# A change to a kernel

A Trainium2 kernel in raw Bass. Each change is traced through the code before it is run; then its result is given, and at the end why.

## The inputs

From the reference program:

~~~python
kernel_name = 'mk_perceiver_d2_seqx_r4_6a7776'
~~~

The reference program's inputs, by name, type and shape:

~~~text
x: float32 [16, 64, 256]
ctx_1024: float32 [16, 1024, 256]
L0_xattn_Wq: float32 [256, 16, 64]
L0_xattn_bq: float32 [16, 64]
L0_xattn_Wk: float32 [256, 16, 64]
L0_xattn_bk: float32 [16, 64]
L0_xattn_Wv: float32 [256, 16, 64]
L0_xattn_bv: float32 [16, 64]
L0_xattn_Wo: float32 [16, 64, 256]
L0_xattn_bo: float32 [256]
L0_attn_wq: float32 [256, 64]
L0_attn_bq: float32 [64]
L0_attn_wqc: float32 [64, 128]
L0_attn_bqc: float32 [128]
L0_attn_wqr: float32 [256, 128]
L0_attn_bqr: float32 [128]
L0_attn_wkv: float32 [256, 64]
L0_attn_bkv: float32 [64]
L0_attn_wkr: float32 [256, 128]
L0_attn_bkr: float32 [128]
L0_attn_wkc: float32 [64, 128]
L0_attn_bkc: float32 [128]
L0_attn_wv: float32 [64, 256]
L0_attn_bv: float32 [256]
L0_attn_wo: float32 [256, 256]
L0_attn_bo: float32 [256]
L0_ffn_theta: float32 [256, 256]
L0_ffn_phi: float32 [256, 256]
L0_ffn_theta_noise: float32 [256, 256]
L0_ffn_phi_noise: float32 [256, 256]
L1_xattn_gamma_x: float32 [256]
L1_xattn_beta_x: float32 [256]
L1_xattn_gamma_l: float32 [256]
L1_xattn_beta_l: float32 [256]
L1_xattn_Wq: float32 [256, 512]
L1_xattn_Wkv: float32 [256, 1024]
L1_xattn_Wo: float32 [512, 256]
L1_attn_Wq: float32 [256, 1024]
L1_attn_Wk: float32 [256, 1024]
L1_attn_Wv: float32 [256, 1024]
L1_attn_Wpost: float32 [1024, 256]
L1_ffn_Wr: float32 [256, 8]
L1_ffn_W1: float32 [8, 256, 1024]
L1_ffn_W2: float32 [8, 1024, 256]
~~~

## The kernel

This version passes the check below. Parts that the changes do not touch are left out, as marked.

~~~python
from contextlib import ExitStack
import numpy as np
import concourse.bass as bass
from concourse import mybir
F32 = mybir.dt.float32
BF16 = mybir.dt.bfloat16
F32R = mybir.dt.float32r
ACT = mybir.ActivationFunctionType
ALU = mybir.AluOpType
AX = mybir.AxisListType
P = 128
B, S, D = 16, 64, 256
T = B * S // P
BT = P // S
KD = D // P
CTX = 1024
KC = CTX // P
BANK = 512
PIECE = CTX // 4
# ... lines 20 to 23 left out
M4, M5 = 4, 8
KEYS = CTX + S
# ... lines 26 to 31 left out
        self.sem, self.n = sem, 0
    def next(self):
        self.n += 1
        return self.n
# ... lines 36 to 48 left out
def semaphores(nc, ctx, k):
    def signal(name):
        return ctx.enter_context(nc.semaphore(name))
# ... lines 52 to 58 left out
    k.own_dve, k.own_pool, k.var_ready, k.sd_ready = (
        signal(n) for n in ("own_dve", "own_pool", "var_ready", "sd_ready"))
    k.p_lT, k.p_q, k.p1_proj, k.p1_qbk, k.p1_S, k.p1_T, k.p1_PV, k.p1_OB, k.p1_out = (
        signal(n) for n in ("p_lT", "p_q", "p1_proj", "p1_qbk", "p1_S", "p1_T", "p1_PV", "p1_OB", "p1_out"))
    k.v1_xs, k.v1_xT, k.v1_q, k.v1_qlow, k.v1_qbk, k.v1_nb, k.v1_P, k.v1_PTlow, k.v1_u, k.v1_at, k.v1_y, k.v1_x, \
        k.v1_stats = (signal("v1_" + n) for n in ("xs", "xT", "q", "qlow", "qbk", "nb", "P", "PTlow", "u", "at", "y",
                                                  "x", "stats"))
    k.a1_qhigh, k.a1_exp, k.a1_PThigh = (signal("a1_" + n) for n in ("qhigh", "exp", "PThigh"))
    k.g_cT, k.g1_rows, k.v1_bias = signal("g_cT"), signal("g1_rows"), signal("v1_bias")
    k.v_xs, k.p_xT, k.v_xT = signal("v_xs"), signal("p_xT"), signal("v_xT")
    k.p2_c, k.p2_r, k.p2_v, k.p2_S, k.p2_T, k.p2_o, k.p2_oT, k.p2_out = (
        signal("p2_" + n) for n in ("c", "r", "v", "S", "T", "o", "oT", "out"))
    k.v2_mask, k.v2_rot, k.v2_v, k.v2_sub, k.v2_smT, k.v2_o, k.v2_oT, k.v2_x = (
        signal("v2_" + n) for n in ("mask", "rot", "v", "sub", "smT", "o", "oT", "x"))
    k.a2_c, k.a2_cc, k.a2_qk, k.a2_exp, k.a2_smT = (signal("a2_" + n) for n in ("c", "cc", "qk", "exp", "smT"))
    k.g2_km = signal("g2_km")
    k.v3_angle, k.a3_trig, k.p3_mm, k.a3_sq, k.v3_sum, k.a3_root, k.v3_x = (
        signal(n) for n in ("v3_angle", "a3_trig", "p3_mm", "a3_sq", "v3_sum", "a3_root", "v3_x"))
    k.d_g4, k.g4_made, k.g5_zero, k.v4_var, k.a4_sd, k.v4_rows = (
# ... lines 78 to 85 stand in the diff
    k.v4_lat = signal("v4_lat")
    k.v5_var, k.a5_sd, k.v5_xs, k.v5_xT, k.v5_v, k.v5_sub, k.v5_P, k.v5_smT, k.v5_x = (
        signal("v5_" + n) for n in ("var", "sd", "xs", "xT", "v", "sub", "P", "smT", "x"))
    k.p5_xT, k.p5_qkv, k.p5_S, k.p5_T, k.p5_o, k.p5_out = (
        signal("p5_" + n) for n in ("xT", "qkv", "S", "T", "o", "out"))
    k.a5_qkv, k.a5_exp, k.a5_smT, k.a5_gelu = (signal("a5_" + n) for n in ("qkv", "exp", "smT", "gelu"))
    k.v6_logit, k.v6_pick, k.v6_slots, k.v6_xe, k.v6_h, k.v6_y, k.v6_x = (
        signal("v6_" + n) for n in ("logit", "pick", "slots", "xe", "h", "y", "x"))
    k.p6_logit, k.p6_route, k.p6_xe, k.p6_H, k.p6_Y, k.p6_out = (
        signal("p6_" + n) for n in ("logit", "route", "xe", "H", "Y", "out"))
    k.a6_xe, k.a6_h, k.a6_high = (signal("a6_" + n) for n in ("xe", "h", "high"))
def storage(nc, ctx, k):
    def sb(name, shape, stack=ctx, dt=F32):
        return stack.enter_context(nc.sbuf_tensor(name, shape, dt))
# ... lines 100 to 103 left out
    k.banks = [ctx.enter_context(nc.psum_tensor(f"bank{n}", [P, 2 * BANK], F32)) for n in range(4)]
# ... lines 105 to 108 left out
    k.ident, k.ones = sb("ident", [P, P]), sb("ones", [P, P])
# ... lines 110 to 120 left out
    k.bq1, k.bk1, k.bv1 = (sb(n, [P, M1]) for n in ("bq1", "bk1", "bv1"))
    k.bo1 = sb("bo1", [P, D])
    k.mask, k.ident16 = sb("mask", [P, S], dt=BF16), sb("ident16", [P, P], dt=BF16)
    k.mean_c, k.rstd_c = sb("mean_c", [P, B * KC]), sb("rstd_c", [P, B * KC])
    with ExitStack() as tmp:
# ... lines 126 to 132 stand in the diff
        k.w_qkv2, k.b_qkv2 = sb("w_qkv2", [P, KD, P], tmp), sb("b_qkv2", [P, 1], tmp)
        k.w_c2, k.w_r2 = sb("w_c2", [P, 2, P], tmp), sb("w_r2", [P, 4, KD, P], tmp)
        k.b_c2, k.b_r2 = sb("b_c2", [P, 2], tmp), sb("b_r2", [P, 4], tmp)
        k.w_v2, k.b_v2 = sb("w_v2", [P, D], tmp), sb("b_v2", [P, D], tmp)
        k.w_o2, k.b_o2 = sb("w_o2", [P, KD, D], tmp), sb("b_o2", [P, D], tmp)
# ... lines 138 to 196 left out
    sb("weights4", [P, 4 * KD * M4 * P])
    k.w_v4, k.rope4, k.gb4 = sb("w_v4", [P, KD, M4 * P]), sb("rope4", [P, 2, CTX]), sb("gb4", [P, 4, D])
    k.w_o4 = sb("w_o4", [P, M4, D])
# ... lines 200 to 202 left out
    k.ctx_buf = [sb("ctx_buf0", [P, KC, D])]
    k.kl4, k.attn4 = sb("kl4", [P, M4, BT, S]), sb("attn4", [P, M4, P])
    k.ctx_buf.append(sb("ctx_buf1", [P, KC, D]))
    k.kcs4 = sb("kcs4", [P, 2, CTX])
    k.Wo5_last = k.kcs4[:, :, :].rearrange("p u c -> p (u c)").rearrange("p (m d) -> p m d", m=M5)
    with ExitStack() as tmp:
        k.xT4, k.lat4 = sb("xT4", [P, KD, P], tmp), two("lat4", [P, BT, D], tmp)
# ... lines 210 to 217 stand in the diff
        [k.big[:, 4096 * n:4096 * n + 2048].rearrange("p (k f) -> p k f", k=KD) for n in range(2)]
    k.w2_ring = [k.ctx_buf[0][:, :, :], k.ctx_buf[1][:, :, :]] + \
        [k.big[:, 4096 * n + 2048:4096 * n + 4096].rearrange("p (f d) -> p f d", d=D) for n in range(2)]
def bank(k, n):
    return k.banks[n // 2][:, (n % 2) * BANK:(n % 2 + 1) * BANK]
def sync_program(sp, k, g, out):
# ... lines 224 to 238 left out
    sp.dma_start(k.bo1[:, :], everywhere("L0_xattn_bo")).then_inc(k.d_w1, 16)
# ... lines 240 to 245 left out
    sp.dma_start(k.b_qkv2[0:DC, :], g["L0_attn_bq"].unsqueeze(1)).then_inc(k.d_w2, 16)
    sp.dma_start(k.b_qkv2[DC:2 * DC, :], g["L0_attn_bkv"].unsqueeze(1)).then_inc(k.d_w2, 16)
# ... lines 248 to 251 left out
    for n, (w, v) in enumerate((("L0_attn_wqr", "L0_attn_bqr"), ("L0_attn_wkr", "L0_attn_bkr"))):
        bc = g[("L0_attn_bqc", "L0_attn_bkc")[n]]
        sp.dma_start(k.b_c2[:, n:n + 1], bc.unsqueeze(1)).then_inc(k.d_w2, 16)
        sp.dma_start(k.w_r2[:, 2 * n, :, :], rows(w)).then_inc(k.d_w2, 16)
        sp.dma_start(k.b_r2[:, 2 * n:2 * n + 1], g[v].unsqueeze(1)).then_inc(k.d_w2, 16)
        for h in range(2):
            to, fro = slice(h * HF, (h + 1) * HF), slice((1 - h) * HF, (2 - h) * HF)
            sp.dma_start(k.w_r2[:, 2 * n + 1, :, to], rows(w)[:, :, fro]).then_inc(k.d_w2, 16)
            sp.dma_start(k.b_r2[to, 2 * n + 1:2 * n + 2], g[v][fro].unsqueeze(1)).then_inc(k.d_w2, 16)
# ... lines 261 to 272 left out
    sp.dma_start(k.beta4[:, :], g["beta4"]).then_inc(k.d_w4, 16)
# ... lines 274 to 277 left out
    def pieces4(b, pieces):
        for n in pieces:
            at = 4 * b + n
            if at >= 2:
                sp.wait_ge(k.g4_normed, at - 1)
            sp.dma_start(k.row4[at % 2], stats_flat[:, at * PIECE:(at + 1) * PIECE].partition_broadcast(P)
                         ).then_inc(k.d_row[at % 2], 16)
# ... lines 285 to 291 left out
    sp.dma_start(k.w_k4[:, :, :], rows("L1_xattn_Wkv")[:, :, 0:M4 * P]).then_inc(k.d_g4, 16)
    sp.dma_start(k.gamma4[:, :], g["gamma4"]).then_inc(k.d_g4, 16)
    sp.dma_start(k.w_q4[:, :, :], rows("L1_xattn_Wq")).then_inc(k.d_w4, 16)
    sp.wait_ge(k.v4_stats, 2)
# ... lines 296 to 302 left out
    sp.dma_start(k.w_v4[:, :, :], rows("L1_xattn_Wkv")[:, :, M4 * P:2 * M4 * P]).then_inc(k.d_w4, 16)
# ... lines 304 to 315 left out
    for t in range(T):
# ... lines 317 to 319 left out
        if t:
            sp.wait_ge(k.p4_A, 8 * t)
# ... lines 322 to 332 left out
        if t < T - 1:
            pieces4(2 * t + 2, range(2, 4))
            sp.wait_ge(k.p4_A, 8 * t + 4)
# ... lines 336 to 339 left out
    sp.wait_ge(k.g4_normed, 4 * B)
    sp.wait_ge(k.d_w5, 16 * 2 * T)
    sp.dma_start(k.Wq5_last, rows("L1_attn_Wq")).then_inc(k.d_w5, 16)
    sp.wait_ge(k.p4_S, 8 * T)
    sp.wait_ge(k.d_w5, 16 * (2 * T + 1))
    sp.dma_start(k.Wo5_last, Wo5_rows).then_inc(k.d_w5, 16)
    sp.wait_ge(k.p4_K, 16 * T)
# ... lines 347 to 351 left out
    sp.wait_ge(k.p4_A, 4 * B)
# ... lines 353 to 365 left out
def pool_program(pool, k):
    own = Own(k.own_pool)
    pool.memset(k.ones[:, :], 1.0).then_inc(own.sem, 1)
    own.next()
    pool.memset(k.ident[:, :], 0.0).then_inc(own.sem, 1)
# ... lines 371 to 375 left out
    def split(raw, high, low, part, cols):
        src = raw[:, part, cols]
        one = k.ones[:, 0:1].unsqueeze(2).broadcast_to(list(src.shape))
        pool.tensor_tensor(high[:, part, cols], src, one, ALU.mult).then_inc(own.sem, 1)
# ... lines 380 to 383 left out
        for kk in range(KD):
# ... lines 385 to 387 left out
    def rows(b, half):
# ... lines 389 to 391 left out
        for c in (4 * half, 4 * half + 2):
            split(k.ctx_raw[b % 2], *k.ctx_hl[b % 2], slice(c, c + 2),
                  slice(0, D)).then_inc(k.g1_rows, 1)
# ... lines 395 to 422 left out
    def columns_normed4(b):
        pool.wait_ge(k.d_ctxT[b % 2], 16 * (B // 2 + b // 2 + 1))
        for n in range(4):
            row, at = k.row4[n % 2], k.stage4[:, :, n * PIECE:(n + 1) * PIECE]
            pool.wait_ge(k.d_row[n % 2], 16 * (2 * b + n // 2 + 2 - n % 2))
            pool.tensor_tensor(at, at, row[:, 0:1, :].broadcast_to([P, KD, PIECE]), ALU.subtract).then_inc(own.sem, 1)
            pool.wait_ge(own.sem, own.next())
            pool.tensor_tensor(at, at, row[:, 1:2, :].broadcast_to([P, KD, PIECE]),
                               ALU.mult).then_inc(k.g4_normed, 1)
    def columns_low4(b):
        for hf in range(2):
            cols = slice(hf * BANK, (hf + 1) * BANK)
            for kk in range(KD):
                pool.wait_ge(k.a4_cT, 4 * b + 2 * hf + kk + 1)
# ... lines 437 to 442 left out
    for u in range(2):
        pool.memset(k.lat4[u][S:P, :, :], 0.0).then_inc(k.g4_made, 1)
        pool.wait_ge(k.g4_made, 2 * u + 1)
        pool.memset(k.probT4[u][S:P, KC, :], 0.0).then_inc(k.g4_made, 1)
# ... lines 447 to 468 left out
def scalar_program(act, k, g):
# ... lines 470 to 479 left out
    QP, TP = bank(k, 6), (bank(k, 4), bank(k, 5))
    def query_high(q):
# ... lines 482 to 484 left out
        act.activation(k.qp1[q % 2][0][:, :, :], QP.rearrange("p (k n) -> p k n", k=KD),
                       ACT.Copy).then_inc(k.a1_qhigh, 1)
    def exponentials(q, pr):
# ... lines 488 to 490 left out
        act.activation(k.prob1[pr][:, :], k.banks[pr][:, :], ACT.Exp, bias=k.nb1[pr][:, 0:1], scale=SCALE1,
                       accum_out=k.rs1[pr][:, 0:1]).then_inc(k.a1_exp, 1)
    def transposed_high(q, pr):
        for hf in range(2):
# ... lines 495 to 497 left out
            act.activation(k.probT1[0][:, hf * 4:(hf + 1) * 4, pr * P:(pr + 1) * P],
                           TP[hf].rearrange("p (c q) -> p c q", c=4), ACT.Copy).then_inc(k.a1_PThigh, 1)
# ... lines 500 to 503 left out
    def compressed(t, ps):
        act.wait_ge(k.p2_c, t + 1)
        act.activation(k.c2[:, :], ps[:, 0:P], ACT.Gelu, bias=k.b_qkv2[:, 0:1]).then_inc(k.a2_c, 1)
    def queries_keys(t, ps):
# ... lines 508 to 511 left out
        act.activation(k.kT2[:, 0, :], ps[:, P:2 * P], ACT.Gelu,
                       bias=k.b_c2[:, 1:2]).then_inc(k.a2_cc, 1)
# ... lines 514 to 516 left out
    def exponentials2(t):
        act.wait_ge(k.v2_sub, t + 1)
        act.activation(k.sm2[:, :, :], k.sm2[:, :, :], ACT.Exp, scale=1.0 / 4.0).then_inc(k.a2_exp, 1)
    def weights2(t):
        act.wait_ge(k.p2_T, 2 * t + 2)
        act.activation(k.smT2[:, 4:8, :], TP[1].rearrange("p (j q) -> p j q", j=4), ACT.Copy).then_inc(k.a2_smT, 1)
# ... lines 523 to 574 left out
    SPS, MISC, U = k.banks[1], bank(k, 6), bank(k, 7)
    def context_columns(b):
        for hf in range(2):
            cols = slice(hf * BANK, (hf + 1) * BANK)
            act.wait_ge(k.g4_normed, 4 * b + 2 * hf + 2)
            if b:
                act.wait_ge(k.p4_K, 8 * b - 1 + hf)
            else:
                act.wait_ge(k.p1_PV, 4 * B)
            for kk in range(KD):
                act.activation(k.ctxT_hl4[0][:, kk, cols], k.stage4[:, kk, cols], ACT.Copy).then_inc(k.a4_cT, 1)
    def turned_queries(t, ps):
        act.wait_ge(k.v4_q, 2 * t + 2)
        for h in range(2):
            for u in range(2):
                at, to = h * S + (1 - u) * 32, h * S + u * 32
                m = act.activation(k.q_bd4[to:to + 32, 1, :, :, h * S:(h + 1) * S],
                                   ps[at:at + 32, :].rearrange("p (m b q) -> p m b q", m=M4, b=BT), ACT.Copy,
                                   scale=1.0 - 2.0 * u)
        m.then_inc(k.a4_qkl, 1)
    def latent_keys(t, ps):
        act.wait_ge(k.p4_kl, t + 1)
        act.activation(k.kl4[:, :, :, :], ps.rearrange("p (m b q) -> p m b q", m=M4, b=BT),
                       ACT.Copy).then_inc(k.a4_qkl, 1)
    def exponentials4(q):
        p = q % 2
# ... lines 601 to 622 stand in the diff
        act.activation(k.sd[:, first:t + 1], k.sd[:, first:t + 1], ACT.Sqrt).then_inc(k.a5_sd, 1)
    def queries5(t, ps=TP):
        qz = k.qz5[:, :, :].rearrange("p m (b x) -> p m b x", x=S)[:, :, 0:3:2, :]
        act.wait_ge(k.g5_zero, 3)
        act.wait_ge(k.p5_qkv, 3 * t + 1)
        for hf in range(2):
            m = act.activation(qz[:, 4 * hf:4 * hf + 4, :, :], ps[hf].rearrange("p (m b x) -> p m b x", m=4, b=BT),
                               ACT.Copy)
        m.then_inc(k.a5_qkv, 1)
    def keys5(t, ps=TP):
# ... lines 633 to 648 left out
    def exponentials5(t):
        act.wait_ge(k.v5_sub, t + 1)
        act.activation(k.sm5[:, :, :, :], k.sm5[:, :, :, :], ACT.Exp, scale=1.0 / 8.0).then_inc(k.a5_exp, 1)
    def transposed5(t, ps=TP):
        act.wait_ge(k.p5_T, 2 * t + 2)
        act.activation(k.smT5[:, 4:8, :], ps[1].rearrange("p (m q) -> p m q", m=4), ACT.Copy).then_inc(k.a5_smT, 1)
    def averages5(t, ps=TP):
# ... lines 656 to 709 left out
    def high6(t):
        act.wait_ge(k.v_xs, 16 + t + 1)
        act.activation(k.xn_hl[0][:, t, :], k.xn[:, t, :], ACT.Copy).then_inc(k.a6_high, 1)
# ... lines 713 to 731 left out
    for kk in range(KD):
        act.wait_ge(k.p6_xe, 2 + kk + 1)
        act.activation(k.xe[:, kk, BANK:2 * BANK], bank(k, 4 + 2 * kk + 1), ACT.Copy).then_inc(k.a6_xe, 1)
    act.wait_ge(k.v6_pick, 2)
    act.activation(k.soft6[:, :, :], k.logit[:, :, :], ACT.Exp).then_inc(k.a6_high, 1)
# ... lines 737 to 743 left out
    for n in range(E):
# ... lines 745 to 747 left out
        act.activation(k.ye_hl[0][:, n, :], bank(k, 4 + n % 2)[:, 0:D], ACT.Copy).then_inc(k.a6_high, 1)
def vector_program(dve, k):
    own = Own(k.own_dve)
    TP = bank(k, 4), bank(k, 5)
# ... lines 752 to 755 left out
    QP, U = bank(k, 6), bank(k, 7)
# ... lines 757 to 768 left out
    def queries(t):
# ... lines 770 to 773 left out
        for half in range(2):
            dve.wait_ge(k.p_q, 2 * t + half + 1)
            for h in range(2):
                r = slice(h * S, (h + 1) * S)
                ps = TP[half][r, :].rearrange("p (m b q) -> p m b q", m=4, b=BT)
                bias = k.bq1[r, half * 4:(half + 1) * 4].unsqueeze(2).unsqueeze(3).broadcast_to([S, 4, BT, S])
                dve.tensor_tensor(k.q_bd1[r, half * 4:(half + 1) * 4, :, r], ps, bias, ALU.add).then_inc(k.v1_q, 1)
# ... lines 781 to 785 left out
    def bias_weights():
        for kk in range(KD):
            dve.tensor_tensor(k.prob1[kk][:, :], k.Wq1[:, kk, :], k.bk_row1, ALU.mult).then_inc(own.sem, 1)
# ... lines 789 to 791 left out
        for kk in range(KD):
# ... lines 793 to 802 left out
        ps = QP[0:S, 0:2 * BT * M1].rearrange("p (b m h) -> p b m h", b=BT, h=2)
# ... lines 804 to 811 left out
    def peak(q, pr):
        dve.wait_ge(k.p1_S, 2 * q + pr + 1)
        dve.tensor_reduce(k.mx1[pr][:, :], k.banks[pr][:, :], AX.X, ALU.max).then_inc(own.sem, 1)
# ... lines 815 to 818 left out
        dve.tensor_scalar(k.nb1[pr][:, :], k.mx1[pr][:, :], qbk, -SCALE1, ALU.add, ALU.mult).then_inc(own.sem, 1)
# ... lines 820 to 822 left out
    def weights(q, pr):
        dve.wait_ge(k.a1_exp, 2 * q + pr + 1)
        dve.reciprocal(k.ri1[pr][:, :], k.rs1[pr][:, :]).then_inc(own.sem, 1)
        dve.wait_ge(own.sem, own.next())
        dve.tensor_scalar(k.prob1[pr][:, :], k.prob1[pr][:, :], k.ri1[pr][:, 0:1], None, ALU.mult).then_inc(k.v1_P, 1)
    def transposed_low(q, pr):
        for hf in range(2):
            dve.wait_ge(k.a1_PThigh, 2 * (2 * q + pr) + hf + 1)
            at = (slice(0, P), slice(hf * 4, (hf + 1) * 4), slice(pr * P, (pr + 1) * P))
            dve.tensor_tensor(k.probT1[1][at], TP[hf].rearrange("p (c q) -> p c q", c=4), k.probT1[0][at],
                              ALU.subtract).then_inc(k.v1_PTlow, 1)
    def averaged(q):
# ... lines 835 to 837 left out
        dve.tensor_copy(k.u1[:, :, :], U.rearrange("p (k n) -> p k n", k=KD)).then_inc(k.v1_u, 1)
    def values(q):
# ... lines 840 to 843 left out
        bias = k.bv1[:, 2 * s:2 * s + 2].unsqueeze(2).broadcast_to([P, 2, S])
        dve.tensor_tensor(k.attn1[:, 2 * s:2 * s + 2, b * S:(b + 1) * S],
                          U[:, 0:2 * S].rearrange("p (r n) -> p r n", r=2), bias, ALU.add).then_inc(k.v1_at, 1)
# ... lines 847 to 863 left out
    def rows_normed(dst, t, which):
        dve.wait_ge(k.sd_ready, 2 + 2 * t + which)
        dve.reciprocal(k.rstd[:, t:t + 1], k.sd[:, t:t + 1]).then_inc(own.sem, 1)
        dve.wait_ge(own.sem, own.next())
        normed(dst, k.x, t).then_inc(k.v_xs, 1)
    def outputs(t):
        dve.wait_ge(k.p1_out, t + 1)
        dve.tensor_tensor(k.y1[:, :], U[:, 0:D], k.bo1[:, :], ALU.add).then_inc(k.v1_y, 1)
# ... lines 872 to 897 left out
    def masks():
        dve.wait_ge(k.ident_ready, 1)
        dve.tensor_copy(k.ident16[:, :], k.ident[:, :]).then_inc(own.sem, 1)
# ... lines 901 to 907 left out
    def rotated(t, ps):
        dve.wait_ge(k.p2_r, t + 1)
        for r in range(4):
            dve.scalar_tensor_tensor(k.t2[:, r, :], ps[:, r * P:(r + 1) * P], k.b_r2[:, r:r + 1],
                                     k.rope2[:, r % 2, :], ALU.add, ALU.mult).then_inc(own.sem, 1)
# ... lines 913 to 916 left out
    def values2(t, ps):
        dve.wait_ge(k.a2_cc, t + 1)
        dve.wait_ge(k.zeroed, 5)
        for h in range(2):
            for b in range(BT):
                rows = slice(b * S, (b + 1) * S)
                v, bias = (a.rearrange("p (j h e) -> p j h e", j=8, h=2)[:, :, h, :]
# ... lines 924 to 926 left out
    def peak2(t):
        ps = k.banks[2][:, :].rearrange("p (h k) -> p h k", h=H2)
        dve.wait_ge(k.p2_S, t + 1)
        dve.tensor_reduce(k.top2[:, :], ps, AX.X, ALU.max).then_inc(own.sem, 1)
# ... lines 931 to 936 left out
    def heads2(t):
        dve.wait_ge(k.p2_o, t + 1)
        parts = [TP[hf][:, 0:4 * 4 * (HD2 + 1)].rearrange("p (j h b e) -> p j h b e", j=4, h=2, b=BT) for hf in range(2)]
        for hf in range(2):
            dve.reciprocal(k.inv2[:, 4 * hf:4 * hf + 4, :, :], parts[hf][:, :, :, :, HD2]).then_inc(own.sem, 1)
# ... lines 942 to 970 left out
    def context_moments():
# ... lines 972 to 977 left out
        dve.tensor_scalar(mean, mean, 0.5, None, ALU.mult).then_inc(own.sem, 1)
        own.next()
        dve.tensor_tensor(var, var, var, ALU.mult).then_inc(own.sem, 1)
        dve.wait_ge(own.sem, own.next())
        dve.tensor_scalar(var, var, 0.25, EPS, ALU.mult, ALU.add).then_inc(own.sem, 1)
# ... lines 983 to 985 left out
        dve.scalar_tensor_tensor(var, stat[2], 1.0 / D, var, ALU.mult, ALU.add).then_inc(k.v4_var, 1)
    def context_deviations():
        dve.wait_ge(k.a4_sd, 1)
        dve.reciprocal(k.rstd_c[:, :], k.rstd_c[:, :]).then_inc(k.v4_stats, 1)
    def context_stats_rows():
        dve.wait_ge(k.p4_stats, 1)
        dve.tensor_copy(k.statsT4, QP[:, 0:2 * P].rearrange("p (n c) -> p n c", n=2)).then_inc(k.v4_stats, 1)
    def key_weights():
        dve.wait_ge(k.d_g4, 6 * 16)
        for kk in range(KD):
            gamma = k.gamma4[:, kk:kk + 1]
            dve.tensor_scalar(k.w_k4_hl[0][:, kk, :], k.w_k4[:, kk, :], gamma, None, ALU.mult).then_inc(own.sem, 1)
# ... lines 998 to 1000 left out
        m.then_inc(k.v4_const, 1)
    def rows_normed4(b, half):
        dve.wait_ge(k.d_ctx[b % 2], 16 * (B // 2 + b // 2 + 1))
        for c in range(half * KC // 2, (half + 1) * KC // 2):
            at, row = b * KC + c, k.ctx_buf[b % 2][:, c, :]
# ... lines 1006 to 1008 left out
    def rows_scaled4(b):
        dve.wait_ge(own.sem, own.n)
        for half in range(2):
            part = k.ctx_buf[b % 2][:, half * KC // 2:(half + 1) * KC // 2, :]
            dve.tensor_tensor(part, part, k.gb4[:, 0:1, :].broadcast_to([P, KC // 2, D]),
                              ALU.mult).then_inc(k.v4_rows, 1)
# ... lines 1015 to 1020 left out
    def normed4(t, src, which):
        dve.wait_ge(k.a4_sd, 1 + 2 * t + which)
        dve.reciprocal(k.rstd[:, t:t + 1], k.sd[:, t:t + 1]).then_inc(own.sem, 1)
        dve.wait_ge(own.sem, own.next())
        dve.tensor_scalar(k.xs4[:, :], src, k.mv[:, t:t + 1, 0], k.rstd[:, t:t + 1], ALU.subtract,
                          ALU.mult).then_inc(own.sem, 1)
# ... lines 1027 to 1032 left out
    def latents4_second(t):
        normed4(t, k.xs4[:, :], 2)
        dve.tensor_tensor(k.xs4[:, :], k.xs4[:, :], k.gb4[:, 2, :], ALU.mult).then_inc(own.sem, 1)
        dve.wait_ge(own.sem, own.next())
        dve.tensor_tensor(k.xs4[:, :], k.xs4[:, :], k.gb4[:, 3, :], ALU.add).then_inc(k.v4_xs, 1)
# ... lines 1038 to 1045 left out
    dve.reciprocal(k.rstd[:, 0:1], k.sd[:, 0:1]).then_inc(own.sem, 1)
# ... lines 1047 to 1054 left out
    for half in range(2):
# ... lines 1056 to 1058 left out
    for t in range(T):
        for n in range(8):
# ... lines 1061 to 1069 left out
            if t == 0 and n == 1:
                dve.wait_ge(k.sd_ready, 2)
                dve.reciprocal(k.rstd[:, 1:T], k.sd[:, 1:T]).then_inc(own.sem, 1)
# ... lines 1073 to 1143 left out
    KPS, SPS, MISC = k.banks[0], k.banks[1], bank(k, 6)
    def latents4_rows(t):
        dve.wait_ge(k.v4_xs, t + 1)
        if t >= 2:
            dve.wait_ge(k.p4_A, 8 * (t - 1))
        for b in range(BT):
            m = dve.tensor_tensor(k.lat4[t % 2][0:S, b, :], k.xs4[b * S:(b + 1) * S, :], k.gb4[b * S:(b + 1) * S, 1, :],
                                  ALU.subtract)
        m.then_inc(k.v4_lat, 1)
    def queries4(t, ps):
        dve.wait_ge(k.p_q, 2 * T + t + 1)
        for h in range(2):
            r = slice(h * S, (h + 1) * S)
            dve.tensor_copy(k.q_bd4[r, 0, :, :, r],
# ... lines 1158 to 1164 stand in the diff
        if q:
            dve.wait_ge(k.p4_S, q)
        for part in range(2):
            m = dve.scalar_tensor_tensor(k.kcs4[:, part, cols], KPS[:, cols], k.kbias4[:, m_:m_ + 1],
                                         k.rope4[:, part, cols], ALU.add, ALU.mult)
        m.then_inc(k.v4_kcs, 1)
# ... lines 1171 to 1204 stand in the diff
    def moments5(t):
        dve.wait_ge(k.v4_x, t + 1)
        dve.bn_stats(k.st6[:, t, :], k.x[:, t, :]).then_inc(own.sem, 1)
        dve.wait_ge(own.sem, own.next())
        dve.bn_aggr(k.mv[:, t, :], k.st6[:, t, :]).then_inc(own.sem, 1)
# ... lines 1210 to 1218 left out
    def rows_normed5(t):
        first = t - 1 if 1 <= t < T - 1 else t
        dve.wait_ge(k.a5_sd, t + 1)
        dve.reciprocal(k.rstd[:, first:t + 1], k.sd[:, first:t + 1]).then_inc(own.sem, 1)
# ... lines 1223 to 1239 left out
    def peak5(t, at=2):
        ps = k.banks[at][:, :].rearrange("p (h k) -> p h k", h=2 * M5)
        dve.wait_ge(k.p5_S, t + 1)
        dve.tensor_reduce(k.top5[:, :], ps, AX.X, ALU.max).then_inc(own.sem, 1)
# ... lines 1244 to 1247 left out
    def weights5(t):
        sm = k.sm5[:, :, :, :].rearrange("p m h k -> p (m h) k")
        dve.wait_ge(k.a5_exp, t + 1)
        dve.tensor_reduce(k.sum5[:, :], sm, AX.X, ALU.add).then_inc(own.sem, 1)
        dve.wait_ge(own.sem, own.next())
        dve.reciprocal(k.sum5[:, :], k.sum5[:, :]).then_inc(own.sem, 1)
        dve.wait_ge(own.sem, own.next())
        dve.tensor_tensor(sm, sm, k.sum5[:, :].unsqueeze(2).broadcast_to([P, 2 * M5, S]), ALU.mult).then_inc(k.v5_P, 1)
    def transposed5(t, ps=TP[0]):
        dve.wait_ge(k.p5_T, 2 * t + 1)
        dve.tensor_copy(k.smT5[:, 0:4, :], ps.rearrange("p (m q) -> p m q", m=4)).then_inc(k.v5_smT, 1)
    def outputs5(t, ps=TP[0]):
        dve.wait_ge(k.p5_out, t + 1)
        dve.wait_ge(own.sem, own.n)
        dve.tensor_tensor(k.x[:, t, :], k.x[:, t, :], ps[:, 0:D], ALU.add).then_inc(k.v5_x, 1)
    averaged(8 * T - 1)
    values(8 * T - 1)
    dve.wait_ge(k.d_w4, 5 * 16)
# ... lines 1266 to 1271 stand in the diff
        keys4(0, half)
    rows_normed(k.xs2[:, :], T - 1, 1)
    for t in range(T):
        for n in range(8):
            q, b, m_ = 8 * t + n, 2 * t + n // 4, n % 4
# ... lines 1277 to 1296 left out
                peak5(t - 1)
            if t == 0 and n == 7:
                outputs2(T - 1, TP[0])
            if t and n == 7:
# ... lines 1301 to 1314 stand in the diff
                latents3(T - 1, TP[0])
            if t < T - 1 and n == 1:
                latents4_columns(t + 1, TP[0])
            if t == 0 and n == 4:
# ... lines 1319 to 1361 left out
    def picked6(first, last):
# ... lines 1363 to 1366 left out
        dve.wait_ge(k.v6_logit, 1 if first == 0 else 2)
        dve.tensor_reduce(k.top6[:, tiles], k.logit[:, tiles, :], AX.X, ALU.max).then_inc(own.sem, 1)
# ... lines 1369 to 1374 left out
        dve.tensor_tensor(k.rank_in[:, tiles, :], k.hot[:, tiles, :], counts, ALU.mult).then_inc(own.sem, 1)
        dve.wait_ge(own.sem, own.next())
        dve.tensor_reduce(k.first6[:, tiles], k.rank_in[:, tiles, :], AX.X, ALU.max).then_inc(own.sem, 1)
# ... lines 1378 to 1380 left out
    def slots6(first, last, ps):
        tiles, n = slice(first, last), last - first
        dve.wait_ge(k.p6_route, 1 if first == 0 else 2)
# ... lines 1384 to 1396 left out
        dve.wait_ge(k.v6_pick, 1 if first == 0 else 2)
        dve.tensor_tensor(k.rank_in[:, tiles, :], k.rank_in[:, tiles, :], k.hot[:, tiles, :],
                          ALU.mult).then_inc(own.sem, 1)
        dve.wait_ge(own.sem, own.next())
        dve.tensor_reduce(k.rank[:, tiles], k.rank_in[:, tiles, :], AX.X, ALU.add).then_inc(own.sem, 1)
# ... lines 1402 to 1406 left out
        dve.scalar_tensor_tensor(k.slot[:, tiles], k.slot[:, tiles], float(CAP * E + 1), k.keep[:, tiles], ALU.add,
                                 ALU.mult).then_inc(own.sem, 1)
# ... lines 1409 to 1411 left out
    def selected6(half, first, last):
        cols = slice(half * BANK, (half + 1) * BANK)
        dve.wait_ge(k.d_i6, 2 * 16)
        for t in range(first, last):
            m = dve.tensor_scalar(k.select[:, t, cols], k.iota6[:, cols], k.slot[:, t:t + 1], None, ALU.is_equal)
        m.then_inc(k.v6_slots, 1)
    dve.wait_ge(k.g_cT, 8 * B)
    for t in range(EARLY):
# ... lines 1420 to 1425 stand in the diff
    outputs4(T - 1)
    moments5(T - 1)
    rows_normed5(T - 1)
    latents5(T - 1, U)
    residual5(T - 1)
    logits6(0, EARLY, MISC)
    picked6(0, EARLY)
    slots6(0, EARLY, MISC)
    for half in range(2):
# ... lines 1435 to 1445 left out
    dve.reciprocal(k.rstd[:, EARLY:T], k.sd[:, EARLY:T]).then_inc(own.sem, 1)
# ... lines 1447 to 1454 left out
    for half in range(2):
# ... lines 1456 to 1459 left out
    for kk in range(KD):
        dve.wait_ge(k.p6_xe, kk + 1)
        dve.tensor_copy(k.xe[:, kk, 0:BANK], bank(k, 4 + 2 * kk)).then_inc(k.v6_xe, 1)
# ... lines 1463 to 1484 left out
    dve.tensor_reduce(k.p_tok[:, :], k.soft6[:, :, :], AX.X, ALU.add).then_inc(own.sem, 1)
    dve.wait_ge(own.sem, own.next())
    dve.reciprocal(k.p_tok[:, :], k.p_tok[:, :]).then_inc(own.sem, 1)
# ... lines 1488 to 1492 left out
def tensor_program(pe, k):
    ident = k.ident
    def flipped(dst, src):
        for kk in range(KD):
# ... lines 1497 to 1500 left out
    QP, U, TP = bank(k, 6), bank(k, 7), (bank(k, 4), bank(k, 5))
# ... lines 1502 to 1508 left out
        for half in range(2):
# ... lines 1510 to 1536 left out
    def scores(q, pr):
# ... lines 1538 to 1543 left out
        for half in range(2):
            cols = slice(half * BANK, (half + 1) * BANK)
# ... lines 1546 to 1569 left out
        for kk in range(KD):
# ... lines 1571 to 1575 left out
    def values(q):
        s = q % 4
        pe.wait_ge(k.v1_u, q + 1)
        for pr in range(2):
            for kk in range(KD):
                for h in range(2):
                    at = (2 * s + pr) * P + h * S
# ... lines 1583 to 1595 left out
        for kk in range(KD):
# ... lines 1597 to 1609 left out
    def context_stats():
        pe.wait_ge(k.v4_stats, 1)
        pe.transpose(QP[:, 0:P], k.mean_c[:, :], ident[:, :])
        pe.transpose(QP[:, P:2 * P], k.rstd_c[:, :], ident[:, :]).then_inc(k.p4_stats, 1)
# ... lines 1614 to 1642 left out
        for kk in range(KD):
# ... lines 1644 to 1655 left out
    def latents4(t, ps):
        pe.wait_ge(k.v4_xs, t + 1)
        flipped(ps, k.xs4).then_inc(k.p_lT, 1)
# ... lines 1659 to 1666 left out
    for t in range(T):
        for n in range(8):
# ... lines 1669 to 1677 left out
            if n == 5 and t == T - 1:
                pe.wait_ge(k.v4_stats, 2)
# ... lines 1680 to 1755 left out
    KPS, SPS, MISC = k.banks[0], k.banks[1], bank(k, 6)
    def queries4(t, ps):
        pe.wait_ge(k.v4_xT, t + 1)
        for m_ in range(M4):
            for kk in range(KD):
                m = pe.matmul(ps[:, m_ * P:(m_ + 1) * P], k.w_q4[:, kk, m_ * P:(m_ + 1) * P], k.xT4[:, kk, :],
                              start=kk == 0, stop=kk == KD - 1)
        m.then_inc(k.p_q, 1)
    def key_bias(ps):
        for m_ in range(M4):
# ... lines 1766 to 1771 stand in the diff
            for kk in range(KD):
                m = pe.matmul(ps[:, m_ * P:(m_ + 1) * P], k.w_k4[:, kk, m_ * P:(m_ + 1) * P], k.xT4[:, kk, :],
                              start=kk == 0, stop=kk == KD - 1)
        m.then_inc(k.p4_kl, 1)
    def keys4(q, half):
        b, m_ = q // M4, q % M4
        if q:
            pe.wait_ge(k.v4_kcs, 2 * (q - 1) + half + 1)
        if m_ == 0:
            pe.wait_ge(k.g_cT, 4 * B + 4 * b + 2 * half + 2)
        cols = slice(half * BANK, (half + 1) * BANK)
        for kk in range(KD):
            for w, c in PASSES:
                m = pe.matmul(KPS[:, cols], k.w_k4_hl[w][:, kk, m_ * P:(m_ + 1) * P], k.ctxT_hl4[c][:, kk, cols],
                              start=kk == 0 and w + c == 0, stop=kk == KD - 1 and w == 1)
        m.then_inc(k.p4_K, 1)
    def scores4(q):
        t, b, m_ = q // 8, q // M4, q % M4
        if q % 8 == 0:
            pe.wait_ge(k.v4_q, 2 * (t + 1))
# ... lines 1792 to 1809 stand in the diff
            if c % 4 == 3:
                m.then_inc(k.p4_T, 1)
    def average4(s, kk):
        t, b = s // 4, s // 2
        if kk == 0:
            pe.wait_ge(k.v4_PT, 2 * (2 * s + 2))
            pe.wait_ge(k.a4_PT, 2 * s + 2)
            if s:
                pe.wait_ge(k.v4_at, s)
# ... lines 1819 to 1822 left out
        if kk == 1:
            pe.wait_ge(k.a4_u, 2 * s + 1)
# ... lines 1825 to 1829 left out
        m.then_inc(k.p4_A, 1)
    def values4(s):
        first = 2 * (s % 2)
        pe.wait_ge(k.a4_u, 2 * s + 2)
        for pr in range(2):
            for kk in range(KD):
                for h in range(2):
                    at = (first + pr) * P + h * S
# ... lines 1838 to 1840 left out
    def outputs4(t):
        pe.wait_ge(k.v4_at, 4 * t + 4)
        for m_ in range(M4):
# ... lines 1844 to 1854 left out
    def queries5(t, ps=TP):
# ... lines 1856 to 1858 left out
    def keys5(t, ps=TP):
# ... lines 1860 to 1866 left out
    def scores5(t, ps=TP):
# ... lines 1868 to 1875 left out
    def transposed5(t, ps=TP):
# ... lines 1877 to 1881 left out
    def averages5(t, ps=TP):
        pe.wait_ge(k.v5_v, t + 1)
        pe.wait_ge(k.a5_qkv, 3 * t + 3)
        for pair in range(M5):
            for b in range(BT):
                at = pair % 4 * P + b * S
# ... lines 1888 to 1890 left out
    def outputs5(t, ps=TP[0]):
# ... lines 1892 to 1908 left out
    pe.wait_ge(k.v4_const, 1)
    for half in range(2):
        keys4(0, half)
    pe.wait_ge(k.v4_const, 2)
    scores4(0)
    pe.wait_ge(k.g4_made, 4)
    for t in range(T):
        for n in range(8):
            q, b = 8 * t + n, 2 * t + n // 4
            if q:
                pe.wait_ge(k.v4_PT, 2 * q)
                pe.wait_ge(k.a4_PT, q)
# ... lines 1921 to 2012 left out
    pe.wait_ge(k.v4_PT, 2 * 8 * T)
    pe.wait_ge(k.a4_PT, 8 * T)
# ... lines 2015 to 2020 left out
        for kk in range(KD):
            m = pe.matmul(ps[:, 0:E], k.xT6[t % 2][:, kk, :], k.w_r6[:, kk, :], start=kk == 0, stop=kk == KD - 1)
        m.then_inc(k.p6_logit, 1)
    def ranks6(first, last, ps):
        n, flat = (last - first) * E, k.hot[:, first:last, :].rearrange("p t e -> p (t e)")
        pe.wait_ge(k.v6_pick, 1 if first == 0 else 2)
# ... lines 2027 to 2029 left out
    def gathered6(half, kk, tiles):
        for t in tiles:
# ... lines 2032 to 2034 left out
            for a in range(2):
                m = pe.matmul(bank(k, 4 + 2 * kk + half), k.xn_hl[a][:, t, kk * P:(kk + 1) * P],
                              k.select[:, t, half * BANK:(half + 1) * BANK], start=t == 0 and a == 0,
                              stop=t == T - 1 and a == 1)
        if t == T - 1:
            m.then_inc(k.p6_xe, 1)
# ... lines 2041 to 2046 stand in the diff
    pe.wait_ge(k.d_w6, 2 * 16)
    for t in range(4):
        flipped6(t, bank(k, t))
    average4(4 * T - 1, 1)
# ... lines 2051 to 2053 left out
    for t in range(2):
        logits6(t, MISC[:, t * E:(t + 1) * E])
    values4(4 * T - 1)
    for t in range(2, 4):
        logits6(t, MISC[:, t * E:(t + 1) * E])
# ... lines 2059 to 2090 left out
    for half in range(2):
        for kk in range(KD):
# ... lines 2093 to 2111 left out
    for half in range(2):
# ... lines 2113 to 2198 left out
~~~

## The check

Each version is built for the chip and then run in the instruction-level simulator with its race detector on. The run must end, and the outputs must be finite and agree with the reference within bounds. A version can fail by a data race, a semaphore race, a deadlock, NaN or inf, wrong values, a read of memory that it has not written, or a refusal by the build. The simulator fills memory that was never written with NaN and refuses most reads of bytes that still belong to an earlier tile.

## Change 1, to the kernel above

~~~diff
--- before.py
+++ after.py
@@ -78,8 +78,8 @@
         signal(n) for n in ("d_g4", "g4_made", "g5_zero", "v4_var", "a4_sd", "v4_rows"))
     k.v4_xs, k.v4_xT, k.v4_q, k.p4_kl, k.a4_qkl, k.v4_const = (
         signal(n) for n in ("v4_xs", "v4_xT", "v4_q", "p4_kl", "a4_qkl", "v4_const"))
-    k.p4_stats, k.v4_stats, k.g4_normed, k.a4_cT, k.p4_K, k.v4_kcs, k.p4_S, k.v4_nb, k.a4_exp, k.v4_P, k.p4_T, k.v4_PT, k.a4_PT = (
-        signal(n) for n in ("p4_stats", "v4_stats", "g4_normed", "a4_cT", "p4_K", "v4_kcs", "p4_S", "v4_nb", "a4_exp", "v4_P", "p4_T",
+    k.p4_stats, k.v4_stats, k.g4_normed, k.a4_cT, k.p4_K, k.v4_kcs, k.p4_S, k.v4_nb, k.a4_exp, k.v4_sums, k.p4_T, k.v4_PT, k.a4_PT = (
+        signal(n) for n in ("p4_stats", "v4_stats", "g4_normed", "a4_cT", "p4_K", "v4_kcs", "p4_S", "v4_nb", "a4_exp", "v4_sums", "p4_T",
                             "v4_PT", "a4_PT"))
     k.p4_A, k.a4_u, k.p4_V, k.v4_at, k.p4_out, k.v4_x = (
         signal(n) for n in ("p4_A", "a4_u", "p4_V", "v4_at", "p4_out", "v4_x"))
@@ -126,7 +126,9 @@
         k.q_bd1 = sb("q_bd1", [P, M1, BT, P], tmp)
     k.xn_hl = k.ye_hl = sb("xn_high", [P, T, D], dt=F32R), xn_low
     k.q_bd4 = k.q_bd1[:, :, :, :].rearrange("p (a m) b q -> p a m b q", a=2)
-    k.xs4, k.beta4, k.kbias4 = sb("xs4", [P, D]), sb("beta4", [P, KD]), sb("kbias4", [P, M4])
+    k.xs4, k.beta4, k.bias4 = sb("xs4", [P, D]), sb("beta4", [P, KD]), sb("bias4", [P, 2 * M4])
+    k.kbias4, k.vbias4 = k.bias4[:, 0:M4], k.bias4[:, M4:2 * M4]
+    k.sums4, k.inv4 = (k.bo1[:, n * P:(n + 1) * P].rearrange("p (h e) -> p h e", h=2) for n in range(2))
     k.gamma4 = sb("gamma4", [P, KD])
     k.w_r6, k.count6 = sb("w_r6", [P, KD, E]), sb("count6", [P, 2 * E])
     with ExitStack() as tmp:
@@ -210,8 +212,10 @@
         k.ctxT_hl4 = halves("ctxT4", [P, KD, CTX], tmp)
         k.prob4, k.probT4 = sb("prob4", [P, KEYS], tmp), two("probT4", [P, KC + 1, 2 * P], tmp)
         k.u4 = sb("u4", [P, KD, 2 * P], tmp)
-        few = sb("few4", [P, 2, 3, 2], tmp)
-        k.mx4, k.nb4, k.rs4 = ([few[:, u, n, :] for u in range(2)] for n in range(3))
+        few = sb("few4", [P, 10, 2], tmp)
+        k.mx4, k.mxl4, k.top4, k.other4 = (few[:, n, :] for n in range(4))
+        k.nb4, k.rs4, k.rl4 = ([few[:, 4 + 3 * u + n, :] for u in range(2)] for n in range(3))
+        k.fold4 = sb("fold4", [P, S], tmp)
     k.aT5_other = k.probT4[0][:, :, :].rearrange("p c q -> p (c q)")[:, 0:M5 * P].rearrange("p (m q) -> p m q", m=M5)
     k.select, k.xe = sb("select6", [P, T, E * CAP], dt=F32R), sb("xe6", [P, KD, E * CAP])
     k.w1_ring = [k.rope4[:, :, :], k.kcs4[:, :, :]] + \
@@ -601,22 +605,28 @@
         act.wait_ge(k.v4_nb, q + 1)
         if q:
             act.wait_ge(k.p4_T, 2 * q)
-        act.activation(k.prob4[:, 0:CTX], SPS[:, :], ACT.Exp, bias=k.nb4[p][:, 0:1], scale=SCALE4,
-                       accum_out=k.rs4[p][:, 0:1])
-        act.activation(k.prob4[:, CTX:KEYS], MISC[:, 0:S], ACT.Exp, bias=k.nb4[p][:, 0:1], scale=SCALE4,
-                       accum_out=k.rs4[p][:, 1:2]).then_inc(k.a4_exp, 1)
+        for h in range(2):
+            cols = slice(h * BANK, (h + 1) * BANK)
+            act.activation(k.prob4[:, cols], SPS[:, cols], ACT.Exp, bias=k.nb4[p][:, h:h + 1], scale=SCALE4,
+                           accum_out=k.rs4[p][:, h:h + 1])
+        for h in range(2):
+            r = slice(h * S, (h + 1) * S)
+            m = act.activation(k.prob4[r, CTX:KEYS], MISC[r, 0:S], ACT.Exp, bias=k.nb4[p][r, h:h + 1], scale=SCALE4,
+                               accum_out=k.rl4[p][r, h:h + 1])
+        m.then_inc(k.a4_exp, 1)
     def rescaled(s, kk):
         act.wait_ge(k.p4_A, 2 * s + kk + 1)
         if s:
             act.wait_ge(k.p4_V, s)
-        act.activation(k.u4[:, kk, :], U[:, kk * 2 * P:(kk + 1) * 2 * P], ACT.Identity,
-                       bias=k.beta4[:, kk:kk + 1]).then_inc(k.a4_u, 1)
+        act.activation(k.u4[:, kk, :], U[:, kk * 2 * P:(kk + 1) * 2 * P],
+                       ACT.Copy).then_inc(k.a4_u, 1)
     def transposed4(q):
         act.wait_ge(k.p4_T, 2 * q + 2)
         if q // 2 >= 2:
             act.wait_ge(k.p4_A, 2 * (q // 2) - 2)
-        act.activation(k.probT4[q // 2 % 2][:, 4:8, q % 2 * P:(q % 2 + 1) * P], TP[1].rearrange("p (c q) -> p c q", c=4),
-                       ACT.Copy).then_inc(k.a4_PT, 1)
+        cols = slice(q % 2 * P + S, (q % 2 + 1) * P)
+        act.activation(k.probT4[q // 2 % 2][:, 0:KC, cols].rearrange("p (f j) q -> p j f q", f=2),
+                       TP[1].rearrange("p (j f q) -> p j f q", j=4, f=2), ACT.Copy).then_inc(k.a4_PT, 1)
     def deviation5(t):
         act.wait_ge(k.v5_var, t + 1)
         first = t - 1 if 1 <= t < T - 1 else t
@@ -1158,7 +1168,7 @@
                             ps[r, :].rearrange("p (m b q) -> p m b q", m=M4, b=BT)).then_inc(k.v4_q, 1)
     def key_bias():
         dve.wait_ge(k.p4_kl, 1)
-        dve.tensor_copy(k.kbias4[:, :], bank(k, 3)[:, 0:M4]).then_inc(k.v4_const, 1)
+        dve.tensor_copy(k.bias4[:, :], bank(k, 3)[:, 0:2 * M4]).then_inc(k.v4_const, 1)
     def keys4(q, half):
         cols, m_ = slice(half * BANK, (half + 1) * BANK), q % M4
         dve.wait_ge(k.p4_K, 2 * q + half + 1)
@@ -1171,34 +1181,48 @@
     def peak4(q):
         p = q % 2
         dve.wait_ge(k.p4_S, q + 1)
-        dve.tensor_reduce(k.mx4[p][:, 0:1], SPS[:, :], AX.X, ALU.max)
-        dve.tensor_reduce(k.mx4[p][:, 1:2], MISC[:, 0:S], AX.X, ALU.max).then_inc(own.sem, 1)
-        dve.wait_ge(own.sem, own.next())
-        dve.tensor_scalar(k.nb4[p][:, 0:1], k.mx4[p][:, 0:1], k.mx4[p][:, 1:2], -SCALE4, ALU.max,
-                          ALU.mult).then_inc(k.v4_nb, 1)
-    def weights4(q):
+        for h in range(2):
+            r = slice(h * S, (h + 1) * S)
+            dve.tensor_reduce(k.mxl4[r, h:h + 1], MISC[r, 0:S], AX.X, ALU.max)
+        dve.tensor_reduce(k.mx4, SPS[:, :].rearrange("p (h c) -> p h c", h=2), AX.X, ALU.max).then_inc(own.sem, 1)
+        dve.wait_ge(own.sem, own.next())
+        dve.tensor_tensor(k.top4, k.mx4, k.mxl4, ALU.max).then_inc(own.sem, 1)
+        dve.wait_ge(own.sem, own.next())
+        for f in range(2):
+            m = dve.tensor_scalar(k.other4[f * S:(f + 1) * S, :], k.top4[(1 - f) * S:(2 - f) * S, :], -SCALE4, None, ALU.mult)
+        m.then_inc(own.sem, 1)
+        dve.wait_ge(own.sem, own.next())
+        dve.scalar_tensor_tensor(k.nb4[p], k.top4, -SCALE4, k.other4, ALU.mult, ALU.min).then_inc(k.v4_nb, 1)
+    def sums4(q):
         p = q % 2
         dve.wait_ge(k.a4_exp, q + 1)
-        dve.tensor_tensor(k.nb4[p][:, 1:2], k.rs4[p][:, 0:1], k.rs4[p][:, 1:2], ALU.add).then_inc(own.sem, 1)
-        dve.wait_ge(own.sem, own.next())
-        dve.reciprocal(k.nb4[p][:, 1:2], k.nb4[p][:, 1:2]).then_inc(own.sem, 1)
-        dve.wait_ge(own.sem, own.next())
-        dve.tensor_scalar(k.prob4[:, :], k.prob4[:, :], k.nb4[p][:, 1:2], None, ALU.mult).then_inc(k.v4_P, 1)
+        dve.tensor_tensor(k.sums4, k.rs4[p].unsqueeze(2).broadcast_to([P, 2, S]),
+                          k.rl4[p].unsqueeze(2).broadcast_to([P, 2, S]), ALU.add).then_inc(k.v4_sums, 1)
+    def inverse4(s):
+        dve.reciprocal(k.inv4, MISC[:, 2 * P:3 * P].rearrange("p (r n) -> p r n", r=2)).then_inc(own.sem, 1)
+        own.next()
     def transposed4(q):
         cols = slice(q % 2 * P, (q % 2 + 1) * P)
         dve.wait_ge(k.p4_T, 2 * q + 1)
         if q // 2 >= 2:
             dve.wait_ge(k.p4_A, 2 * (q // 2) - 2)
+        if q % 2 == 0 and q:
+            inverse4(q // 2 - 1)
         dve.tensor_copy(k.probT4[q // 2 % 2][0:S, KC, cols], MISC[0:S, P:2 * P]).then_inc(k.v4_PT, 1)
-        dve.tensor_copy(k.probT4[q // 2 % 2][:, 0:4, cols],
-                        TP[0].rearrange("p (c q) -> p c q", c=4)).then_inc(k.v4_PT, 1)
+        cols = slice(q % 2 * P, q % 2 * P + S)
+        dve.tensor_copy(k.probT4[q // 2 % 2][:, 0:KC, cols].rearrange("p (f j) q -> p j f q", f=2),
+                        TP[0].rearrange("p (j f q) -> p j f q", j=4, f=2)).then_inc(k.v4_PT, 1)
     def values4(s):
         t, b, first = s // 4, s // 2 % 2, 2 * (s % 2)
         dve.wait_ge(k.p4_V, s + 1)
         if t:
             dve.wait_ge(k.p4_out, t)
-        dve.tensor_copy(k.attn4[:, first:first + 2, b * S:(b + 1) * S],
-                        U[:, 0:2 * S].rearrange("p (r n) -> p r n", r=2)).then_inc(k.v4_at, 1)
+        attn = k.attn4[:, first:first + 2, b * S:(b + 1) * S]
+        dve.wait_ge(own.sem, own.n)
+        dve.tensor_tensor(attn, U[:, 0:2 * S].rearrange("p (r n) -> p r n", r=2), k.inv4, ALU.mult).then_inc(own.sem, 1)
+        dve.wait_ge(own.sem, own.next())
+        dve.tensor_tensor(attn, attn, k.vbias4[:, first:first + 2].unsqueeze(2).broadcast_to([P, 2, S]),
+                          ALU.add).then_inc(k.v4_at, 1)
     def outputs4(t):
         dve.wait_ge(k.p4_out, t + 1)
         dve.tensor_tensor(k.x[:, t, :], k.x[:, t, :], U[:, 0:D], ALU.add).then_inc(k.v4_x, 1)
@@ -1266,6 +1290,11 @@
     queries4(0, bank(k, 0))
     key_bias()
     outputs(T - 1)
+    dve.memset(k.mxl4, -3.0e38)
+    for u in range(2):
+        dve.memset(k.rl4[u], 0.0)
+    dve.tensor_tensor(k.fold4[:, :], k.ident[:, 0:S], k.ident[:, S:P], ALU.add).then_inc(own.sem, 1)
+    dve.wait_ge(own.sem, own.next())
     latents4_rows(0)
     dve.wait_ge(k.v4_const, 2)
     for half in range(2):
@@ -1301,14 +1330,13 @@
                 transposed5(t - 1)
             if q + 1 < 8 * T:
                 keys4(q + 1, 0)
+                keys4(q + 1, 1)
             if t >= 2 and n == 2:
                 moments6(t - 2).then_inc(own.sem, 1)
                 own.next()
             if t and n == 2:
                 moments5(t - 1)
-            weights4(q)
-            if q + 1 < 8 * T:
-                keys4(q + 1, 1)
+            sums4(q)
             if t == 0 and n == 0:
                 rotated(T - 1, TP[1])
             if t == 1 and n == 0:
@@ -1420,6 +1448,8 @@
         normed6(t)
     for t in range(4):
         latents6(t, bank(k, t))
+    dve.wait_ge(k.p4_A, 8 * T - 1)
+    inverse4(4 * T - 1)
     values4(4 * T - 1)
     for t in range(4, EARLY):
         latents6(t, bank(k, t - 4))
@@ -1766,6 +1796,10 @@
             for kk in range(KD):
                 pe.matmul(ps[:, m_:m_ + 1], k.w_k4[:, kk, m_ * P:(m_ + 1) * P], k.beta4[:, kk:kk + 1], start=kk == 0,
                           stop=kk == KD - 1)
+        for m_ in range(M4):
+            for kk in range(KD):
+                pe.matmul(ps[:, M4 + m_:M4 + m_ + 1], k.w_v4[:, kk, m_ * P:(m_ + 1) * P], k.beta4[:, kk:kk + 1],
+                          start=kk == 0, stop=kk == KD - 1)
     def latent_keys(t, ps):
         pe.wait_ge(k.v4_xT, t + 1)
         for m_ in range(M4):
@@ -1792,18 +1826,25 @@
             pe.wait_ge(k.a4_qkl, 2 * t + 2)
         if q:
             pe.wait_ge(k.a4_exp, q)
-        for half in range(2):
-            pe.wait_ge(k.v4_kcs, 2 * q + half + 1)
-            cols = slice(half * BANK, (half + 1) * BANK)
-            for part in range(2):
-                pe.matmul(SPS[:, cols], k.q_bd4[:, part, m_, b % 2, :], k.kcs4[:, part, cols], start=part == 0,
-                          stop=part == 1)
+        for part in range(2):
+            for half in range(2):
+                if part == 0:
+                    pe.wait_ge(k.v4_kcs, 2 * q + half + 1)
+                for h in range(2):
+                    r = slice(h * S, (h + 1) * S)
+                    pe.matmul(SPS[half * S:(half + 1) * S, h * BANK:(h + 1) * BANK], k.q_bd4[r, part, m_, b % 2, r],
+                              k.kcs4[r, part, half * BANK:(half + 1) * BANK], start=part == 0, stop=part == 1)
         if q:
             pe.wait_ge(k.v4_PT, 2 * q - 1)
+            sums4(q - 1)
         pe.matmul(MISC[:, 0:S], k.q_bd4[:, 0, m_, b % 2, :], k.kl4[:, m_, b % 2, :], start=True,
                   stop=True).then_inc(k.p4_S, 1)
+    def sums4(q):
+        pe.wait_ge(k.v4_sums, q + 1)
+        at = 2 * P + q % 2 * S
+        pe.matmul(MISC[:, at:at + S], k.sums4.rearrange("p h e -> p (h e)"), k.fold4[:, :], start=True, stop=True)
     def transposed4(q):
-        pe.wait_ge(k.v4_P, q + 1)
+        pe.wait_ge(k.a4_exp, q + 1)
         pe.transpose(MISC[0:S, P:2 * P], k.prob4[:, CTX:KEYS], ident[:, :])
         for c in range(KC):
             m = pe.transpose(TP[c // 4][:, (c % 4) * P:(c % 4 + 1) * P], k.prob4[:, c * P:(c + 1) * P], ident[:, :])
@@ -2041,6 +2082,7 @@
     pe.wait_ge(k.v4_PT, 2 * 8 * T)
     pe.wait_ge(k.a4_PT, 8 * T)
     averages5(T - 2)
+    sums4(8 * T - 1)
     average4(4 * T - 1, 0)
     pe.wait_ge(k.v4_kcs, 16 * T)
     pe.wait_ge(k.a4_exp, 8 * T)
~~~

### Trace

1. Hunks in order.
 - Semaphore v4_P becomes v4_sums.
 - bias4 holds kbias4 and vbias4. sums4 and inv4 alias bo1 columns 0:128 and 128:256.
 - few4 is recut, and fold4 is added.
 - ACT exponentials run per head. The beta bias leaves `rescaled`. ACT's transposed copy takes TP[1] columns for h=1.
 - The DVE bias copy widens to 8 columns. peak4, sums4, inverse4, transposed4 and values4 are new or changed. memsets and fold4 are added.
 - DVE keys4(q+1, 1) moves before sums4(q). At the end comes `inverse4(4 * T - 1)` after `wait_ge(k.p4_A, 8 * T - 1)`.
 - PE gains value-bias matmuls in bank 3, 64x64 score tiles, sums matmuls into MISC columns 256:384, and a transpose wait on a4_exp.

2. Score algebra. The output is `SPS[half * S:(half + 1) * S, h * BANK:...]`, so a partition is (key half f, query) and a column is (head h, key). q_bd4[r, part, m, b, r] is the nonzero 64x64 block of head h. Row tile 0 writes bank 2 and row tile 1 writes bank 3. The Trainium skill's PSUM page warns about two row tiles in one bank, and these differ. Each `start` clears its own bank and two quadrants, so the four groups do not disturb each other.

3. Does the peak agree across both halves? mx4 is [P, 2]. mxl4 gets the local peak only at (f=h, h) and is -3e38 elsewhere from the memset. other4 swaps the 64-partition halves with the -SCALE4 factor, and nb4 takes the min. Both halves hold the same negated maximum. Each dependent step has an own.sem wait, and the memsets are followed by the waited fold4 instruction. Closed.

4. Do the sums match? rs4 holds the context sum per half and head. rl4 is written at (r, h), with zeros elsewhere from the memset. sums4 broadcasts h over 64 columns, and fold4 adds partitions q and q+64. The result at partition (h, e), column q is the full denominator. For q=0 columns 256:320 are written, for q=1 320:384, which matches inverse4's (r, n).

5. Is the transpose layout right? TP[h] holds (j, f, query), and the destination chunk is f*4+j in columns q%2*128 + h*64. DVE handles h=0 and ACT h=1, both with `"p (f j) q -> p j f q"`. The local chunk keeps (h, query). All 128 columns of every chunk are filled.

6. Does normalisation after V stay correct? lat4 rows are latents minus beta and context rows omit beta, so V = Wv u / sum + Wv beta. vbias4 supplies the second term. Each bank 3 column completes its kk pair before the next start. PE's d_w4 wait before key_bias is left out. beta4, w_q4 and w_v4 all count on d_w4 and DVE waits 5*16, so nothing printed shows w_v4 late.

7. Can sums4 in SBUF be overwritten early? PE sums4(q-1) precedes the p4_S increment of scores4(q). DVE sums4(q) waits a4_exp q+1, behind v4_nb q+1 and p4_S q+1. For q=1 the PE read of sums(0) precedes p4_S=2. bo1's own last reader, outputs(T-1), is earlier on DVE. Closed.

8. MISC inside the loop. PE sums4(q-1) follows `wait_ge(k.v4_PT, 2 * q - 1)`, which is the increment on DVE's MISC copy of q-1. inverse4 stands before that copy in the same function, and DVE is strict FIFO. At q=2, inverse4(0) waits p4_T 5, after sums 0 and 1. At q=3, sums4(2) waits v4_PT 5, after inverse4(0). No overlap in a middle trip.

9. Could the new waits deadlock? v4_sums q is incremented on DVE before the v4_PT value 2q-1 that scores4(q) already waits for. DVE keys4(q+1, 1) needs p4_K from PE keys4(q+1, 1) and p4_S q+1, neither of which needs sums4(q). The transpose now needs only ACT. No cycle shows. The exact slot of values4(s) relative to transposed4(2s+2) is left out.

10. The tail. PE: `sums4(8 * T - 1)`, average4(31, 0) giving p4_A 63 (T=8), later average4(31, 1), `logits6(t, MISC[...])` for t=0,1, `values4(31)`, then logits6 for t=2,3 into MISC. DVE: latents6(0..3), then wait p4_A 63, then inverse4(31), which reads MISC[:, 256:384]. The p4_A wait orders the sums before the read. What keeps the logits matmuls away from the read?

11. logits6(t) reads xT6[t % 2], filled by latents6(t). DVE issues all four latents6 before inverse4, so none of their signals can hold PE behind the inverse. Reuse of the two xT6 slots makes latents6(2) and (3) need logits 0 and 1 finished, so those two are earlier than inverse4. logits6(2) and (3) remain. They follow PE values4(31), which waits only `a4_u, 2 * s + 2`, from ACT's rescaled(31, 1), which waits p4_A 64 and p4_V 31. The DVE signal following inverse4 is v4_at of values4(31), consumed by outputs4(7), and that is not shown ahead of logits6(2).

12. Bytes: logits use columns 2E to 4E, low in bank 6, and the read uses 256:384, so values survive. The bank and all four quadrants coincide, however. The Trainium skill's PSUM page says a TensorE write and a VectorE read of one bank and quadrant collide even at disjoint columns. The loop respects this by holding the MISC[:, 0:S] write until DVE has copied MISC[0:S, 128:256]. Before the change DVE did not read MISC at this place.

13. Weighing: arithmetic, layout and loop ordering hold. The tail has a DVE read of bank 6 and PE writes of bank 6 from logits6(2) and (3) with no printed edge either way. Unseen lines of logits6 could add a wait, but one for its operand would be satisfied before inverse4. The forecast is a reported PSUM bank conflict near the end of attention 4.

Verdict before the run: it fails with a data race (chance of passing: 27 in 100).

### Result

The version failed with a data race.

~~~text
PsumBankConflict: PSUM bank conflict (core 0): PE WRITE(bank3) and the earlier DVE READ(bank3) both use PSUM bank 6, partitions 0-31, and nothing orders them: the earlier instruction is DVE instruction #3079 and engine PE is only synchronized with DVE instructions through #3077.
Prior Instruction I-10036 : DVE Reciprocal wait:S[p4_A]>=63 out=[dt.float32@bo1_set+128:[[256, 128], [1, 128]]] in=[dt.float32@bank3_set+256:[[1024, 128], [1, 128]]]  update:S[own_dve]++1
Current Instruction I-23350 :  PE Matmult wait:S[v_xT]>=19 out=[dt.float32@bank3_set+16:[[1024, 128], [1, 8]]] in=[dt.float32@w_r6_set:[[16, 128], [1, 8]], dt.float32@xT6_0_set:[[256, 128], [1, 128]]] start_tensor_calc=True stop_tensor_calc=False tile_size=(128, 128) tile_position=(0, 0) 
~~~

## Trying a fix

Steps 10 to 12 found it. The DVE Reciprocal is `inverse4(4 * T - 1)` behind `p4_A` 63. The PE Matmult at column 16, reading `xT6_0`, is `logits6(2)`; its `v_xT` wait of 19 covers DVE only through #3077, before Reciprocal #3079.

~~~diff
--- before.py
+++ after.py
@@ -2097,4 +2097,5 @@
         logits6(t, MISC[:, t * E:(t + 1) * E])
     values4(4 * T - 1)
+    pe.wait_ge(k.v4_at, 4 * T)
     for t in range(2, 4):
         logits6(t, MISC[:, t * E:(t + 1) * E])
~~~

`v4_at` reaches 4T only when the last DVE `values4` ends, and its multiply waits for `inverse4` through own.sem, so both remaining logits follow the read. DVE needs only `p4_V` 32, earlier `p4_out` and transposes 0 to 3, all issued before the new PE wait, so no cycle shows. The left-out reuse waits of xT6 and a later fault hidden by this one remain the risks. Chance of passing: 87 in 100.

The patched version passed the check.

The run confirms that the new PE edge removes the conflict and brings no deadlock; it was not run on a chip. It cures the fault and keeps the whole change, giving up the overlap of `logits6(2)` and `logits6(3)` with the reciprocal and with the multiply and add of `values4`. The forecast's "DVE needs only `p4_V` 32, earlier `p4_out` and transposes 0 to 3" is false: `inverse4` also stands behind `p4_A` 63, issued earlier on PE.

## Why change 1 failed

The deciding rule, in the message and in the Trainium skill's PSUM page, is that a TensorE write and a VectorE read must not meet in one bank and quadrant, even at disjoint columns. Before the change no DVE read of `MISC` stood between `latents6(3)` and `values4(4 * T - 1)`, so these lines needed no edge. By that page a chip would be harmed when the two overlap: PSUM_COLLISION and wrong read data (not run).

The trace in hindsight. The forecast was right. Step 11 decided it, by noting that all four latents6 are issued before inverse4 and that logits6(2) and (3) remain; step 12 gave the bank and quadrant rule. Step 11's account of xT6 slot reuse, ordering logits 0 and 1 before the inverse, rested on left-out lines, as did the operand wait of logits6; the printed `v_xT>=19` settles the latter. The place of values4(s) in the loop, left open in step 9, and the PE d_w4 wait in step 6 gave no failure in the patched version, which leaves both as they were.

To carry over. When a change adds a VectorE read of a PSUM bank, find the next TensorE write to any column of that bank in a quadrant that the read uses. Check that a wait at or ahead of that write on PE's queue covers the read, directly or through another engine, and not only an earlier instruction on the reader's queue.
